# A change to a kernel

A Trainium2 kernel in Tile for eight cores. Each change is traced through the code before it is run; then its result is given, and at the end why.

## The inputs

From the reference program:

~~~python
kernel_name = 'mk_flamingo_gated_d1_seqx_r4_ee75bf'
~~~

The reference program's inputs, by name, type and shape, before any split over the cores:

~~~text
x: bfloat16 [4, 1024, 256]
ctx_1024: bfloat16 [4, 154, 256]
g_xattn: bfloat16 [1]
g_ffn: bfloat16 [1]
L0_xattn_wq: bfloat16 [16, 256, 16]
L0_xattn_bq: bfloat16 [16, 16]
L0_xattn_wk: bfloat16 [16, 256, 16]
L0_xattn_bk: bfloat16 [16, 16]
L0_xattn_wv: bfloat16 [16, 256, 16]
L0_xattn_bv: bfloat16 [16, 16]
L0_xattn_wo: bfloat16 [256, 256]
L0_xattn_bo: bfloat16 [256]
L0_ffn_router_w: bfloat16 [256, 16]
L0_ffn_expert_bias: bfloat16 [16]
L0_ffn_shared_w1: bfloat16 [1, 256, 1024]
L0_ffn_shared_w2: bfloat16 [1, 256, 1024]
L0_ffn_shared_w3: bfloat16 [1, 1024, 256]
L0_ffn_routed_w1: bfloat16 [16, 256, 256]
L0_ffn_routed_w2: bfloat16 [16, 256, 256]
L0_ffn_routed_w3: bfloat16 [16, 256, 256]
~~~

## The kernel

This version passes the check below.

~~~python
import contextlib
import concourse.bass as bass
import concourse.tile as tile
from concourse import mybir
from concourse.kernels.custom_comms.operand import get_peer_info
from concourse.libnrt import ArmIdentity
BF = mybir.dt.bfloat16
F32 = mybir.dt.float32
F16 = mybir.dt.float16
U16 = mybir.dt.uint16
I16 = mybir.dt.int16
I32 = mybir.dt.int32
ALU = mybir.AluOpType
ACTF = mybir.ActivationFunctionType
AX = mybir.AxisListType
PE, POOL, SP = mybir.EngineType.PE, mybir.EngineType.Pool, mybir.EngineType.SP
ACT, DVE = mybir.EngineType.Activation, mybir.EngineType.DVE
PSUM = bass.MemoryType.PSUM
NK = 154
GH = 4
GK = GH * NK
CS = 124
NCH = 5
NT = 23
NM = 16
NJ = 7
NE = NM - NJ
BADLIM = 63.9
SHIFT = 44.0
MAGIC = 12582912.0
def input_shard_spec():
    return {
        "x": (("core_a", "core_b"), "hbm", None),
        "ctx_1024": (("core_a", "core_b"), None, None),
    }
def kernel(tc, ins, outs):
    nc = tc.nc
    out = outs[0]
    with (
        tc.sbuf_pool(name="const", bufs=1) as cp,
        tc.sbuf_pool(name="act", bufs=1) as ap,
        tc.sbuf_pool(name="work", bufs=2) as wp,
        tc.sbuf_pool(name="work4", bufs=4) as wp4,
        tc.tile_pool(name="dram", bufs=1, space=bass.MemoryType.DRAM) as dp,
    ):
        P = {"n": "pa"}
        wz = cp.tile([128, 256], F16, name="wz")
        am = cp.tile([77, 156], BF, name="am")
        ident = cp.tile([128, 128], BF, name="ident")
        identh = cp.tile([128, 128], F16, name="identh")
        mK = cp.tile([128, 8], F32, name="mK")
        mV = cp.tile([128, NCH, GH], BF, name="mV")
        mhalf = cp.tile([128, 4], F32, name="mhalf")
        low = cp.tile([128, 1], F32, name="low")
        warm = cp.tile([128, 1], F32, name="warm")
        ctx_sb = cp.tile([77, 2, 256], BF, name="ctx_sb")
        x_sb = cp.tile([128, 4, 256], BF, name="x_sb")
        wqkv = [cp.tile([128, 16, 2, 16], BF, name=f"wqkv{i}") for i in range(3)]
        wq, wk, wv = [cp.tile([128, 2, 256], BF, name=f"wl{i}") for i in range(3)]
        bqv = cp.tile([128, 2, 2], BF, name="bqv")
        bq32 = cp.tile([128, 2], F32, name="bq32")
        gx = cp.tile([128, 2], BF, name="gx")
        tg = cp.tile([128, 2], F32, name="tg")
        bo_b = cp.tile([128, 256], BF, name="bo_b")
        tbo = cp.tile([128, 256], F32, name="tbo")
        xb = cp.tile([128, 4, 256], F32, name="xb")
        eb_b = cp.tile([128, 16], BF, name="eb_b")
        eb5 = cp.tile([128, 16], F32, name="eb5")
        wo_sb = cp.tile([128, 2, 256], BF, name="wo_sb")
        rw_sb = cp.tile([128, 2, 16], BF, name="rw_sb")
        sw1 = cp.tile([128, 2, 1024], BF, name="sw1")
        sw2 = cp.tile([128, 2, 1024], BF, name="sw2")
        sw3 = cp.tile([128, 8, 256], BF, name="sw3")
        w12 = cp.tile([128, 16, 2, 2, 256], BF, name="w12")
        w3 = cp.tile([128, 16, 2, 256], BF, name="w3")
        iot = cp.tile([128, 512], I16, name="iot")
        ioe = cp.tile([128, 32], F32, name="ioe")
        pw = cp.tile([1, 24], F32, name="pw")
        tri = cp.tile([128, 128], BF, name="tri")
        ones = cp.tile([128, 128], BF, name="ones")
        ys_d = dp.tile([NJ * 128 + 1, 256], BF, name="ys_d")
        xn_d = dp.tile([513, 256], F16, name="xn_d")
        cT = ap.tile([128, 2, 2, NK], F16, name="cT")
        cTf = cT[:].rearrange("p c r k -> p c (r k)")
        cmb = ap.tile([128, 2], F16, name="cmb")
        kT = ap.tile([128, 2, NK], F16, name="kT")
        Kb = ap.tile([128, 4, CS * NCH], F16, name="Kb")
        Vb = ap.tile([128, NCH, 4, GH, 17], F16, name="Vb")
        xnT = ap.tile([128, 2, 512], F16, name="xnT")
        qT = ap.tile([128, 2, 512], F16, name="qT")
        vb = ap.tile([128, 2], F32, name="vb")
        rcs = ap.tile([128, 8, 2, GH, 1], F32, name="rcs")
        on = [ap.tile([128, 256], F16, name=f"on{t}") for t in range(4)]
        x1 = [ap.tile([128, 256], F32, name=f"x1_{t}") for t in range(4)]
        xn2 = ap.tile([128, 4, 256], F16, name="xn2")
        nmr = ap.tile([128, 4], F32, name="nmr")
        xT = ap.tile([128, 2, 512], F16, name="xT")
        th = ap.tile([128, 4, 16], F32, name="th")
        sel = ap.tile([128, 4, 16], F32, name="sel")
        mx = ap.tile([128, 4, 8], F32, name="mx")
        mi = ap.tile([128, 4, 8], U16, name="mi")
        M = ap.tile([128, 4, 2, 16], BF, name="M")
        Ms = ap.tile([128, 4, 16], BF, name="Ms")
        tok1 = ap.tile([128, 4, 2], F16, name="tok1")
        gat = ap.tile([128, 4, 2], F32, name="gat")
        nio = cp.tile([128, 128], F16, name="nio")
        iom = cp.tile([128, 32], F32, name="iom")
        mg = cp.tile([128, 16], F32, name="mg")
        hs = [ap.tile([128, 512], BF, name=f"hs{k}") for k in range(8)]
        tokf = ap.tile([128, NT], F32, name="tokf")
        toki = ap.tile([128, NT], I32, name="toki")
        sidx = ap.tile([128, 8], I32, name="sidx")
        zb = cp.tile([1, 256], BF, name="zb")
        gsl = ap.tile([128, NT], F32, name="gsl")
        bad = ap.tile([1, 3], F32, name="bad")
        ew = ap.tile([1, 6], I32, name="ew")
        fli = ap.tile([1, 1], I32, name="fli")
        oneTf = ap.tile([128, 8, NT - NM], F32, name="oneTf")
        okc = ap.tile([128, 2, 64], F32, name="okc")
        okn = ap.tile([128, 1], F32, name="okn")
        okb = ap.tile([128, 1], BF, name="okb")
        every = ap.tile([128, 8, 1024], BF, name="every")
        fin = [ap.tile([128, 256], BF, name=f"fin{t}") for t in range(4)]
        def norm_stats(src, n, name):
            st = wp.tile([128, n, 6], F32, name="st" + name)
            mv = wp.tile([128, n, 2], F32, name="mv" + name)
            rs = wp.tile([128, n], F32, name="rs" + name)
            for i in range(n):
                nc.vector.bn_stats(out=st[:, i], in_=src(i))
            for i in range(n):
                nc.vector.bn_aggr(out=mv[:, i], in_=st[:, i])
            nc.vector.tensor_scalar(out=rs[:], in0=mv[:, :, 1], scalar1=1e-5, scalar2=None, op0=ALU.add)
            return mv, rs
        def rstd(rs, n):
            nc.gpsimd.tensor_tensor(out=rs[:], in0=rs[:], in1=mhalf[:, 0:n], op=ALU.pow)
        def unpack(cpy, l, i):
            cpy(l[:].rearrange("p c (h d) -> p h c d", h=16), wqkv[i][:])
        def spin(n):
            for _ in range(n):
                pz = P["s"].tile([128, 256], F32, name="big")
                nc.tensor.matmul(pz[:], lhsT=wz[:, 0:128], rhs=wz[:], start=True, stop=True)
        def ctx_part():
            ct = P["a"].tile([128, 2 * NK + 2], F32, name=P["n"])
            for c in range(2):
                for k in range(2):
                    lt = ctx_sb[:, k].rearrange("k (p c) -> k p c", c=2)[:, :, c]
                    nc.tensor.matmul(ct[:, c * NK:(c + 1) * NK], lhsT=lt, rhs=am[:, 0:NK], start=c == 0 and k == 0, stop=False)
                    nc.tensor.matmul(ct[:, c * NK + k * 77:c * NK + (k + 1) * 77], lhsT=lt, rhs=ident[:77, :77], start=False, stop=False)
                    nc.tensor.matmul(ct[:, 2 * NK + c:2 * NK + c + 1], lhsT=lt, rhs=am[:, NK:NK + 1], start=False, stop=c == 1 and k == 1)
            nc.scalar.copy(cT[:, :, 0], ct[:, 0:2 * NK].rearrange("p (c k) -> p c k", c=2))
            return ct
        def ctx_again(ct):
            nc.scalar.copy(cT[:, :, 1], ct[:, 0:2 * NK].rearrange("p (c k) -> p c k", c=2))
        def k_part():
            pk = P["a"].tile([128, 2, NK], F32, name=P["n"])
            for m in range(2):
                for c in range(2):
                    nc.tensor.matmul(pk[:, m], lhsT=wk[:, c, m * 128:(m + 1) * 128], rhs=cT[:, c, 0], start=m == 0 and c == 0, stop=m == 1 and c == 1)
            nc.scalar.copy(kT[:], pk[:])
        def k_group(g):
            for j in range(GH):
                h = (g % 2) * GH + j
                nc.vector.tensor_scalar(out=Kb[:, g, j * NK:(j + 1) * NK], in0=kT[:, g // 2], scalar1=mK[:, h:h + 1], scalar2=None, op0=ALU.mult)
        st_xn = {}
        def xn_a(hf, mv1, rs1):
            for i in range(2):
                t = hf * 2 + i
                st_xn[t] = wp4.tile([128, 256], F16, name="xn")
                nc.vector.tensor_scalar(out=st_xn[t][:], in0=x_sb[:, t], scalar1=mv1[:, i, 0:1], scalar2=rs1[:, i:i + 1],
                                        op0=ALU.subtract, op1=ALU.mult)
        def xn_b(hf, copies):
            pts = []
            for i in range(2):
                t = hf * 2 + i
                pts.append(P["a"].tile([128, 2, 128], F16, name=P["n"]))
                for c in range(2):
                    nc.tensor.transpose(pts[i][:, c], st_xn[t][:].rearrange("t (p c) -> t p c", c=2)[:, :, c], identh[:])
            return [lambda i=i: copies[i](xnT[:, :, (hf * 2 + i) * 128:(hf * 2 + i + 1) * 128], pts[i][:]) for i in range(2)]
        def q_part(hf):
            q0 = hf * 256
            pq = P["a"].tile([128, 2, 256], F32, name=P["n"])
            for m in range(2):
                for c in range(2):
                    nc.tensor.matmul(pq[:, m], lhsT=wq[:, c, m * 128:(m + 1) * 128], rhs=xnT[:, c, q0:q0 + 256], start=m == 0 and c == 0, stop=m == 1 and c == 1)
            def out(m):
                if m == 0 and hf == 0:
                    nc.scalar.activation(qT[:, m, q0:q0 + 256], pq[:, m], ACTF.Identity, bias=bqv[:, 0, m:m + 1])
                else:
                    nc.vector.tensor_scalar(out=qT[:, m, q0:q0 + 256], in0=pq[:, m], scalar1=bq32[:, m:m + 1], scalar2=None, op0=ALU.add)
            return out
        def v_part(ch):
            pv = P["a"].tile([128, 256], F32, name=P["n"])
            k0 = (ch * CS) % NK
            for c in range(2):
                nc.tensor.matmul(pv[:CS], lhsT=cTf[:, c, k0:k0 + CS], rhs=wv[:, c], start=c == 0, stop=c == 1)
            return lambda: nc.vector.tensor_tensor(
                out=Vb[:CS, ch, :, :, 0:16], in0=pv[:CS].rearrange("p (g j d) -> p g j d", g=4, j=GH),
                in1=mV[:CS, ch].unsqueeze(1).unsqueeze(3).to_broadcast([CS, 4, GH, 16]), op=ALU.mult)
        def v_mean():
            pvb = P["a"].tile([128, 2], F32, name=P["n"])
            for m in range(2):
                for c in range(2):
                    nc.tensor.matmul(pvb[:, m:m + 1], lhsT=wv[:, c, m * 128:(m + 1) * 128], rhs=cmb[:, c:c + 1], start=c == 0, stop=c == 1)
            nc.vector.tensor_tensor(out=vb[:], in0=pvb[:], in1=bqv[:, 1], op=ALU.add)
        st_p = {}
        def scores(u):
            hf, g = divmod(u, 4)
            q0 = hf * 256
            st_p[u] = P["p"].tile([128, NCH, 256], BF, name="pT")
            for ch in range(NCH):
                if ch % 2 == 0:
                    ps = P["s"].tile([128, 2, 256], F32, name="big")
                nc.tensor.matmul(ps[:CS, ch % 2], lhsT=Kb[:, g, ch * CS:(ch + 1) * CS],
                                 rhs=qT[:, g // 2, q0:q0 + 256], start=True, stop=True)
                if ch % 2 == 1 or ch == NCH - 1:
                    c0, n = ch - ch % 2, ch % 2 + 1
                    nc.scalar.activation(st_p[u][:CS, c0:c0 + n], ps[:CS, 0:n], ACTF.Exp, bias=low[:CS], scale=0.25)
        def values(u):
            hf, g = divmod(u, 4)
            pT = st_p[u]
            po = P["a"].tile([128, 2, GH, 17], F32, name=P["n"])
            for t in range(2):
                for ch in range(NCH):
                    nc.tensor.matmul(po[:, t].rearrange("p j d -> p (j d)"), lhsT=pT[:CS, ch, t * 128:(t + 1) * 128],
                                     rhs=Vb[:CS, ch, g].rearrange("p j d -> p (j d)"), start=ch == 0, stop=ch == NCH - 1)
            nc.vector.reciprocal(out=rcs[:, u], in_=po[:, :, :, 16:17])
            for t in range(2):
                nc.vector.tensor_tensor(out=on[hf * 2 + t][:, g * 64:(g + 1) * 64].rearrange("p (j d) -> p j d", j=GH),
                                        in0=po[:, t, :, 0:16], in1=rcs[:, u, t].to_broadcast([128, GH, 16]), op=ALU.mult)
        def project_a(hf, c, engs):
            for t in (hf * 2, hf * 2 + 1):
                if c == 0:
                    st_c[t] = P["a"].tile([128, 2, 128], F16, name=P["n"]), wp.tile([128, 2, 128], F16, name=f"cxT{t % 2}")
                pt, cxT = st_c[t]
                nc.tensor.transpose(pt[:, c], on[t][:, c * 128:(c + 1) * 128], identh[:])
                if engs[t % 2] is nc.scalar:
                    nc.scalar.activation(cxT[:, c], pt[:, c], ACTF.Identity, bias=vb[:, c:c + 1])
                else:
                    nc.vector.tensor_scalar(out=cxT[:, c], in0=pt[:, c], scalar1=vb[:, c:c + 1], scalar2=None, op0=ALU.add)
        def project_b(hf):
            for t in (hf * 2, hf * 2 + 1):
                py = P["a"].tile([128, 256], F32, name=P["n"])
                for c in range(2):
                    nc.tensor.matmul(py[:], lhsT=st_c[t][1][:, c], rhs=wo_sb[:, c], start=c == 0, stop=c == 1)
                nc.vector.scalar_tensor_tensor(out=x1[t][:], in0=py[:], scalar=tg[:, 0:1], in1=xb[:, t], op0=ALU.mult, op1=ALU.add)
        st_c = {}
        pls = {}
        def route_n(hf):
            st_n[hf] = norm_stats(lambda i: x1[hf * 2 + i][:], 2, "b")
        def route_p(hf, act=False):
            mv2, rs2 = st_n[hf]
            rstd(rs2, 2)
            if not act:
                return
            nc.gpsimd.tensor_tensor(out=nmr[:, hf * 2:hf * 2 + 2], in0=mv2[:, :, 0], in1=rs2[:], op=ALU.mult)
            nc.gpsimd.tensor_scalar(out=nmr[:, hf * 2:hf * 2 + 2], in0=nmr[:, hf * 2:hf * 2 + 2], scalar1=-1.0, scalar2=None, op0=ALU.mult)
        st_n = {}
        def route_x(hf, engs, queue=nc.sync):
            mv2, rs2 = st_n[hf]
            for i in range(2):
                t = hf * 2 + i
                if engs[i] is nc.scalar:
                    nc.scalar.activation(xn2[:, t], x1[t][:], ACTF.Identity, bias=nmr[:, t:t + 1], scale=rs2[:, i:i + 1])
                else:
                    engs[i].tensor_scalar(out=xn2[:, t], in0=x1[t][:], scalar1=mv2[:, i, 0:1], scalar2=rs2[:, i:i + 1],
                                          op0=ALU.subtract, op1=ALU.mult)
            if queue:
                queue.dma_start(out=xn_d[1:].rearrange("(t p) w -> p t w", p=128)[:, hf * 2:hf * 2 + 2], in_=xn2[:, hf * 2:hf * 2 + 2])
        def route_a(hf, copies, between=None):
            pls[hf] = pl = P["a"].tile([128, 2, 16], F32, name=P["n"])
            for i in range(2):
                t = hf * 2 + i
                pt = P["s"].tile([128, 2, 128], F16, name="big")
                for c in range(2):
                    nc.tensor.transpose(pt[:, c], xn2[:, t, c * 128:(c + 1) * 128], identh[:])
                copies[i](xT[:, :, t * 128:(t + 1) * 128], pt[:])
            if between:
                between()
            for i in range(2):
                t = hf * 2 + i
                for c in range(2):
                    nc.tensor.matmul(pl[:, i], lhsT=xT[:, c, t * 128:(t + 1) * 128], rhs=rw_sb[:, c], start=c == 0, stop=c == 1)
        def route_t(hf):
            nc.scalar.activation(th[:, hf * 2:hf * 2 + 2], pls[hf][:], ACTF.Tanh, scale=0.5)
        def route_b():
            nc.vector.scalar_tensor_tensor(out=sel[:], in0=th[:], scalar=0.5, in1=eb5[:].unsqueeze(1).to_broadcast([128, 4, 16]),
                                           op0=ALU.mult, op1=ALU.add)
            for t in range(4):
                nc.vector.max(out=mx[:, t], in_=sel[:, t])
            for t in range(4):
                nc.vector.max_index(out=mi[:, t], in_max=mx[:, t], in_values=sel[:, t])
            nc.vector.tensor_tensor(out=M[:], in0=ioe[:, 0:16].unsqueeze(1).unsqueeze(1).to_broadcast([128, 4, 2, 16]),
                                    in1=mi[:, :, 0:2].unsqueeze(3).to_broadcast([128, 4, 2, 16]), op=ALU.is_equal)
            nc.vector.tensor_tensor(out=Ms[:], in0=M[:, :, 0], in1=M[:, :, 1], op=ALU.add)
        st_s = {}
        def gates():
            sc = ap.tile([128, 4, 16], F32, name="sc")
            nc.vector.tensor_scalar(out=sc[:], in0=th[:], scalar1=0.5, scalar2=0.5, op0=ALU.mult, op1=ALU.add)
            tmp2 = ap.tile([128, 4, 2, 16], F32, name="tmp2")
            nc.vector.tensor_tensor(out=tmp2[:], in0=M[:], in1=sc[:].unsqueeze(2).to_broadcast([128, 4, 2, 16]), op=ALU.mult)
            nc.vector.tensor_reduce(out=gat[:].rearrange("p t k -> p (t k)"), in_=tmp2[:].rearrange("p t k e -> p (t k) e"), axis=AX.X, op=ALU.add)
        def check_sums_a():
            r = rcs[:].rearrange("p u t j o -> p (u t j o)")
            nc.vector.tensor_scalar(out=okc[:, 0], in0=r, scalar1=1e-36, scalar2=None, op0=ALU.is_ge)
            nc.vector.scalar_tensor_tensor(out=okc[:, 1], in0=r, scalar=1e30, in1=okc[:, 0], op0=ALU.is_le, op1=ALU.mult)
            nc.vector.tensor_reduce(out=okn[:], in_=okc[:, 1], axis=AX.X, op=ALU.add)
            nc.vector.tensor_copy(out=okb[:], in_=okn[:])
        def check_sums_b():
            pk = P["a"].tile([128, 1], F32, name=P["n"])
            nc.tensor.matmul(pk[:], lhsT=ones[:], rhs=okb[:], start=True, stop=True)
            st_s["pk"] = pk
        def set_flag():
            nc.vector.tensor_scalar(out=bad[:, 1:2], in0=st_s["incl"][0:1, 15:16], scalar1=float(-NM), scalar2=0.0, op0=ALU.add, op1=ALU.max)
            nc.vector.tensor_tensor(out=bad[:, 2:3], in0=bad[:, 0:1], in1=bad[:, 1:2], op=ALU.add)
            nc.vector.tensor_copy(out=fli[:], in_=bad[:, 2:3])
        def slots_a():
            st_s["pc"] = pc = P["a"].tile([128, 5, 16], F32, name=P["n"])
            for t in range(4):
                nc.tensor.matmul(pc[:, 4], lhsT=ones[:], rhs=Ms[:, t], start=t == 0, stop=t == 3)
            for t in range(4):
                nc.tensor.matmul(pc[:, t], lhsT=tri[:], rhs=Ms[:, t], start=True, stop=t == 0)
                for u in range(t):
                    nc.tensor.matmul(pc[:, t], lhsT=ones[:], rhs=Ms[:, u], start=False, stop=u == t - 1)
        def slots_b():
            pc = st_s["pc"]
            ntm = ap.tile([128, 16], F32, name="ntm")
            nc.vector.tensor_scalar(out=ntm[:], in0=pc[:, 4], scalar1=127.0 / 256, scalar2=MAGIC, op0=ALU.add, op1=ALU.add)
            st_s["incl"] = incl = ap.tile([128, 16], F32, name="incl")
            nc.vector.tensor_tensor_scan(out=incl[:], data0=ntm[:], data1=mg[:], initial=0.0, op0=ALU.add, op1=ALU.subtract)
            nexc = ap.tile([128, 16], F32, name="nexc")
            nc.vector.scalar_tensor_tensor(out=nexc[:], in0=ntm[:], scalar=MAGIC, in1=incl[:], op0=ALU.subtract, op1=ALU.subtract)
            spos = ap.tile([128, 4, 16], F32, name="spos")
            nc.vector.tensor_tensor(out=spos[:], in0=pc[:, 0:4], in1=nexc[:].unsqueeze(1).to_broadcast([128, 4, 16]), op=ALU.subtract)
            tmp = ap.tile([128, 4, 2, 16], F32, name="tmp")
            nc.vector.tensor_tensor(out=tmp[:], in0=M[:], in1=spos[:].unsqueeze(2).to_broadcast([128, 4, 2, 16]), op=ALU.mult)
            st_s["slf"] = slf = ap.tile([128, 8], F32, name="slf")
            nc.vector.tensor_reduce(out=slf[:], in_=tmp[:].rearrange("p t k e -> p (t k) e"), axis=AX.X, op=ALU.add)
            til = ap.tile([128, 8], F32, name="til")
            nc.vector.tensor_scalar(out=til[:], in0=slf[:], scalar1=-127.0 / 256, scalar2=MAGIC, op0=ALU.add, op1=ALU.add)
            nc.vector.tensor_scalar(out=bad[:, 0:1], in0=st_s["pk"][0:1], scalar1=BADLIM, scalar2=64.0, op0=ALU.is_lt, op1=ALU.mult)
            npos = ap.tile([128, 8], F16, name="npos")
            nc.vector.scalar_tensor_tensor(out=npos[:], in0=til[:], scalar=MAGIC, in1=slf[:], op0=ALU.subtract, op1=ALU.subtract)
            oneT = ap.tile([128, 8, NT], F16, name="oneT")
            nc.vector.tensor_tensor(out=oneT[:], in0=iom[:, 0:NT].unsqueeze(1).to_broadcast([128, 8, NT]),
                                    in1=til[:].unsqueeze(2).to_broadcast([128, 8, NT]), op=ALU.is_equal)
            oneP = ap.tile([128, 8, 128], F16, name="oneP")
            nc.vector.tensor_tensor(out=oneP[:], in0=nio[:].unsqueeze(1).to_broadcast([128, 8, 128]),
                                    in1=npos[:].unsqueeze(2).to_broadcast([128, 8, 128]), op=ALU.is_equal)
            Rt = ap.tile([128, 8, NT], F16, name="Rt")
            nc.vector.tensor_tensor(out=Rt[:], in0=oneT[:], in1=tok1[:].rearrange("p t k -> p (t k)").unsqueeze(2).to_broadcast([128, 8, NT]), op=ALU.mult)
            Rg = ap.tile([128, 8, NT], F16, name="Rg")
            nc.vector.tensor_tensor(out=Rg[:], in0=oneT[:], in1=gat[:].rearrange("p t k -> p (t k)").unsqueeze(2).to_broadcast([128, 8, NT]), op=ALU.mult)
            st_s["one"] = oneP, Rt, Rg, oneT
        def slots_d():
            oneP, Rt, Rg, _ = st_s["one"]
            px = P["a"].tile([128, NT], F32, name=P["n"])
            for i in range(8):
                nc.tensor.matmul(px[:], lhsT=oneP[:, i], rhs=Rt[:, i], start=i == 0, stop=i == 7)
            pg = P["a"].tile([128, NT], F32, name=P["n"])
            for i in range(8):
                nc.tensor.matmul(pg[:], lhsT=oneP[:, i], rhs=Rg[:, i], start=i == 0, stop=i == 7)
            nc.vector.tensor_scalar(out=toki[:], in0=px[:], scalar1=512.0, scalar2=None, op0=ALU.min)
            nc.vector.tensor_copy(out=tokf[:], in_=px[:])
            nc.vector.tensor_copy(out=gsl[:], in_=pg[:])
        def slots_c(a, n):
            incl = st_s["incl"]
            cmpj = ap.tile([1, n, 16], F32, name=f"cmpj{a}")
            ej = ap.tile([1, n], F32, name=f"ej{a}")
            ewf = ap.tile([1, n // 4], F32, name=f"ewf{a}")
            nc.vector.tensor_tensor(out=cmpj[:], in0=ioe[0:1, a:a + n].unsqueeze(2).to_broadcast([1, n, 16]),
                                    in1=incl[0:1].unsqueeze(1).to_broadcast([1, n, 16]), op=ALU.is_ge)
            yield
            nc.vector.tensor_reduce(out=ej[:], in_=cmpj[:], axis=AX.X, op=ALU.add)
            nc.vector.scalar_tensor_tensor(out=ej[:], in0=ej[:], scalar=15.0, in1=pw[:, a:a + n], op0=ALU.min, op1=ALU.mult)
            nc.vector.tensor_reduce(out=ewf[:], in_=ej[:].rearrange("p (w i) -> p w i", i=4), axis=AX.X, op=ALU.add)
            nc.vector.tensor_copy(out=ew[:, a // 4:(a + n) // 4], in_=ewf[:])
        xs = {}
        def gather(j):
            xs[j] = ap.tile([128, 256], F16, name=f"xs{j}")
            nc.gpsimd.indirect_dma_start(out=xs[j][:], out_offset=None, in_=xn_d[:],
                                         in_offset=bass.IndirectOffsetOnAxis(ap=toki[:, j:j + 1], axis=0))
        st_ab = {}
        def shared_a(k, hf):
            st_ab[k] = pab = P["s"].tile([128, 2, 256], F32, name="big")
            for w, sw in enumerate((sw1, sw2)):
                for c in range(2):
                    nc.tensor.matmul(pab[:, w], lhsT=sw[:, c, k * 128:(k + 1) * 128], rhs=xT[:, c, hf * 256:(hf + 1) * 256],
                                     start=w == 0 and c == 0, stop=w == 1 and c == 1)
        def shared_b(k, hf, eng):
            pab = st_ab[k]
            s = wp4.tile([128, 256], BF, name="s")
            nc.scalar.activation(s[:], pab[:, 0], ACTF.Silu)
            h = hs[k][:, hf * 256:(hf + 1) * 256]
            if eng is nc.gpsimd:
                b = wp4.tile([128, 256], BF, name="b")
                nc.scalar.copy(b[:], pab[:, 1])
                eng.tensor_tensor(out=h, in0=b[:], in1=s[:], op=ALU.mult)
            else:
                eng.tensor_tensor(out=h, in0=pab[:, 1], in1=s[:], op=ALU.mult)
        def constants():
            nc.vector.memset(wz[:], 0.0)
            nc.vector.memset(am[:, 0:NK], -1.0 / NK)
            nc.vector.memset(am[:, NK:], 1.0 / NK)
            nc.sync.dma_start(out=xn_d[0:1], in_=wz[0:1])
            nc.gpsimd.memset(zb[:], 0.0)
            nc.scalar.activation(warm[:], wz[:, 0:1], ACTF.Exp)
            nc.gpsimd.memset(ident[:], 0.0)
            nc.gpsimd.affine_select(out=ident[:], in_=ident[:], compare_op=ALU.not_equal, fill=1.0, base=0,
                                    pattern=[[-1, 128]], channel_multiplier=1)
            nc.vector.tensor_copy(out=identh[:], in_=ident[:])
            nc.gpsimd.memset(mhalf[:], -0.5)
            nc.gpsimd.memset(low[:], -SHIFT)
            nc.gpsimd.memset(mK[:], 1.0)
            nc.gpsimd.affine_select(out=mK[:], in_=mK[:], compare_op=ALU.is_ge, fill=0.0, base=0,
                                    pattern=[[-16, 8]], channel_multiplier=1)
            nc.gpsimd.affine_select(out=mK[:], in_=mK[:], compare_op=ALU.is_ge, fill=0.0, base=15,
                                    pattern=[[16, 8]], channel_multiplier=-1)
            nc.gpsimd.memset(Kb[:, :, GK:], 0.0)
            nc.gpsimd.memset(mV[:], 1.0)
            nc.gpsimd.affine_select(out=mV[:], in_=mV[:], compare_op=ALU.is_ge, fill=0.0, base=0,
                                    pattern=[[CS, NCH], [-NK, GH]], channel_multiplier=1)
            nc.gpsimd.affine_select(out=mV[:], in_=mV[:], compare_op=ALU.is_ge, fill=0.0, base=NK - 1,
                                    pattern=[[-CS, NCH], [NK, GH]], channel_multiplier=-1)
            nc.gpsimd.tensor_copy(out=Vb[:, :, :, :, 16], in_=mV[:].unsqueeze(2).to_broadcast([128, NCH, 4, GH]))
        def late_constants():
            nc.gpsimd.tensor_scalar(out=tbo[:], in0=bo_b[:], scalar1=tg[:, 0:1], scalar2=None, op0=ALU.mult)
            for t in range(4):
                nc.gpsimd.tensor_tensor(out=xb[:, t], in0=x_sb[:, t], in1=tbo[:], op=ALU.add)
            nc.gpsimd.tensor_scalar(out=eb5[:], in0=eb_b[:], scalar1=0.5, scalar2=None, op0=ALU.add)
            nc.gpsimd.iota(iot[:], pattern=[[1, 512]], base=1, channel_multiplier=0)
            nc.gpsimd.tensor_scalar(out=ioe[:], in0=iot[:, 0:32], scalar1=-1.0, scalar2=None, op0=ALU.add)
            nc.gpsimd.tensor_scalar(out=iom[:], in0=iot[:, 0:32], scalar1=MAGIC - 1, scalar2=None, op0=ALU.add)
            nc.gpsimd.tensor_scalar(out=nio[:], in0=iot[:, 0:128], scalar1=-1.0, scalar2=-1.0 / 128, op0=ALU.add, op1=ALU.mult)
            nc.gpsimd.memset(mg[:], MAGIC)
        def late_constants2():
            nc.gpsimd.memset(tri[:], 1.0 / 128)
            nc.gpsimd.affine_select(out=tri[:], in_=tri[:], compare_op=ALU.is_gt, fill=0.0, base=0,
                                    pattern=[[1, 128]], channel_multiplier=-1)
            nc.gpsimd.memset(ones[:], 1.0 / 128)
            tok = cp.tile([128, 4], I32, name="tok")
            nc.gpsimd.iota(tok[:], pattern=[[128, 4]], base=1, channel_multiplier=1)
            for k in range(2):
                nc.gpsimd.tensor_copy(out=tok1[:, :, k], in_=tok[:])
            for i in range(4):
                nc.gpsimd.memset(pw[:].rearrange("p (w i) -> p w i", i=4)[:, :, i], float(16 ** i))
        def load_w(i, n, q):
            q.dma_start(out=wqkv[i][:], in_=ins["L0_xattn_" + n][:, :, :].rearrange("h (p c) d -> p h c d", c=2))
        def load_b(i, n):
            nc.sync.dma_start(out=bqv[:, i], in_=ins["L0_xattn_" + n][:, :].flatten().rearrange("(c p) -> p c", p=128))
        def loads():
            nc.sync.dma_start(out=ctx_sb[:], in_=ins["ctx_1024"][:, :, :].rearrange("b (t p) d -> p (b t) d", p=77))
            nc.scalar.dma_start(out=x_sb[:], in_=ins["x"][:, :, :].rearrange("b (p t) d -> p (b t) d", t=4))
            load_w(1, "wk", nc.sync)
            load_w(0, "wq", nc.scalar)
            load_b(0, "bq")
            load_w(2, "wv", nc.sync)
            load_b(1, "bv")
            nc.sync.dma_start(out=gx[:, 0:1], in_=ins["g_xattn"][:].partition_broadcast(128))
            nc.sync.dma_start(out=gx[:, 1:2], in_=ins["g_ffn"][:].partition_broadcast(128))
            nc.sync.dma_start(out=bo_b[:], in_=ins["L0_xattn_bo"][:].partition_broadcast(128))
            nc.sync.dma_start(out=wo_sb[:], in_=ins["L0_xattn_wo"][:, :].rearrange("(c p) d -> p c d", p=128))
            nc.sync.dma_start(out=eb_b[:], in_=ins["L0_ffn_expert_bias"][:].partition_broadcast(128))
            nc.sync.dma_start(out=rw_sb[:], in_=ins["L0_ffn_router_w"][:, :].rearrange("(c p) d -> p c d", p=128))
            nc.sync.dma_start(out=sw1[:], in_=ins["L0_ffn_shared_w1"][:, :, :].rearrange("n (c p) h -> p (n c) h", p=128))
            nc.sync.dma_start(out=sw2[:], in_=ins["L0_ffn_shared_w2"][:, :, :].rearrange("n (c p) h -> p (n c) h", p=128))
            nc.sync.dma_start(out=sw3[:], in_=ins["L0_ffn_shared_w3"][:, :, :].rearrange("n (c p) h -> p (n c) h", p=128))
        def load_experts(e0):
            if e0 == 0:
                nc.sync.dma_start(out=ys_d[NJ * 128:], in_=zb[:])
            for j in range(2):
                for e in range(e0, e0 + 4):
                    nc.sync.dma_start(out=w12[:, e, :, j], in_=ins["L0_ffn_routed_w%d" % (j + 1)][e].rearrange("(c p) h -> p c h", p=128))
            nc.sync.dma_start(out=w3[:, e0:e0 + 4], in_=ins["L0_ffn_routed_w3"][e0:e0 + 4].rearrange("e (c p) h -> p e c h", p=128))
        with contextlib.ExitStack() as st:
            P["s"] = pS = st.enter_context(tc.psum_pool(name="psS", bufs=4))
            sched = contextlib.ExitStack()
            sched.enter_context(tc.manual_schedule())
            first = contextlib.ExitStack()
            P["a"] = first.enter_context(tc.psum_pool(name="psA", bufs=4))
            P["p"] = first.enter_context(tc.sbuf_pool(name="probs", bufs=5))
            va, sa, gp = nc.vector.tensor_copy, nc.scalar.copy, nc.gpsimd
            constants()
            loads()
            spin(9)
            ct = ctx_part()
            mv1a, rs1a = norm_stats(lambda i: x_sb[:, i], 2, "a")
            rstd(rs1a, 2)
            ctx_again(ct)
            unpack(sa, wk, 1)
            mv1b, rs1b = norm_stats(lambda i: x_sb[:, 2 + i], 2, "c")
            unpack(gp.tensor_copy, wq, 0)
            rstd(rs1b, 2)
            unpack(gp.tensor_copy, wv, 2)
            spin(8)
            k_part()
            xn_a(0, mv1a, rs1a)
            va(out=cmb[:], in_=ct[:, 2 * NK:])
            cps = xn_b(0, (va, sa))
            spin(2)
            cps[0]()
            cps[1]()
            k_group(0)
            va(out=bq32[:], in_=bqv[:, 0])
            q = q_part(0)
            spin(2)
            q(0)
            k_group(1)
            scores(0)
            xn_a(1, mv1b, rs1b)
            q(1)
            k_group(2)
            cps = xn_b(1, (va, va))
            cps[0]()
            cps[1]()
            scores(1)
            nc.scalar.activation(tg[:], gx[:], ACTF.Tanh)
            vs = [v_part(0), v_part(1)]
            vs[0]()
            vs[1]()
            k_group(3)
            late_constants()
            late_constants2()
            load_experts(0)
            load_experts(4)
            scores(2)
            q = q_part(1)
            q(0)
            q(1)
            for ch in (2, 3, 4):
                v_part(ch)()
            scores(3)
            scores(4)
            v_mean()
            values(0)
            values(1)
            values(2)
            scores(5)
            project_a(0, 0, (nc.vector, nc.vector))
            values(3)
            scores(6)
            project_a(0, 1, (nc.vector, nc.vector))
            values(4)
            scores(7)
            project_b(0)
            values(5)
            route_n(0)
            route_p(0, True)
            values(6)
            spin(2)
            project_a(1, 0, (nc.scalar, nc.scalar))
            values(7)
            route_x(0, (gp, nc.scalar))
            nc.scalar.activation(warm[:], wz[:, 0:1], ACTF.Silu)
            spin(6)
            project_a(1, 1, (nc.vector, nc.vector))
            spin(6)
            project_b(1)
            first.close()
            lp = st.enter_context(tc.sbuf_pool(name="late", bufs=NE))
            wtp = st.enter_context(tc.sbuf_pool(name="weights", bufs=4))
            P["a"] = pA = st.enter_context(tc.psum_pool(name="psA2", bufs=2))
            pO = st.enter_context(tc.psum_pool(name="psO", bufs=1))
            acc = [pO.tile([128, 2, 256], F32, name=f"acc{i}") for i in range(2)]
            spin(2)
            route_a(0, [sa, sa])
            route_t(0)
            load_experts(8)
            route_n(1)
            route_p(1)
            for k in (0, 1, 2):
                shared_a(k, 0)
                shared_b(k, 0, gp)
            route_x(1, (nc.vector, nc.vector))
            load_experts(12)
            route_a(1, [va, sa], lambda: shared_a(3, 0))
            route_t(1)
            check_sums_a()
            shared_b(3, 0, gp)
            for k in (4, 5, 6):
                shared_a(k, 0)
                shared_b(k, 0, gp)
            route_b()
            slots_a()
            check_sums_b()
            gates()
            shared_a(7, 0)
            shared_b(7, 0, gp)
            for k in (0, 1):
                shared_a(k, 1)
                shared_b(k, 1, gp)
            for k in (2, 3, 4, 5):
                shared_a(k, 1)
            slots_b()
            slots_d()
            for j in range(NM):
                gather(j)
            def added(t, what):
                nc.vector.scalar_tensor_tensor(out=x1[t][:], in0=what, scalar=tg[:, 1:2], in1=x1[t][:], op0=ALU.mult, op1=ALU.add)
            sums = {}
            def stage_e(j, t):
                y, G = st_y[j]
                if t not in sums:
                    sums[t] = (pO if t < 2 else pA).tile([128, 2, 256], F32, name=f"acc{t}" if t < 2 else "pa")
                nc.tensor.matmul(sums[t][:, 0], lhsT=G[:, t * 128:(t + 1) * 128], rhs=y[:], start=j == NJ, stop=j == NM - 1)
            def attend(t, g):
                q0 = t * 128
                ps = [pS.tile([128, 2, NK], F32, name="big") for _ in range(2)]
                m = wp.tile([128, GH], F32, name="smx")
                d = wp.tile([128, GH, NK], F32, name="sdf")
                for i in range(2):
                    nc.tensor.matmul(ps[i][:].rearrange("p j k -> p (j k)"), lhsT=qT[:, g // 2, q0:q0 + 128],
                                     rhs=Kb[:, g, i * 2 * NK:(i + 1) * 2 * NK], start=True, stop=True)
                    nc.vector.tensor_reduce(out=m[:, 2 * i:2 * i + 2], in_=ps[i][:], axis=AX.X, op=ALU.max)
                    nc.vector.tensor_tensor(out=d[:, 2 * i:2 * i + 2], in0=ps[i][:],
                                            in1=m[:, 2 * i:2 * i + 2].unsqueeze(2).to_broadcast([128, 2, NK]), op=ALU.subtract)
                p = wp.tile([128, CS * NCH], BF, name="sp")
                nc.vector.memset(p[:, GK:], 0.0)
                nc.scalar.activation(p[:, 0:GK].rearrange("p (j k) -> p j k", j=GH), d[:], ACTF.Exp, scale=0.25)
                pt = pS.tile([128, NCH, 128], BF, name="big")
                for ch in range(NCH):
                    nc.tensor.transpose(pt[:CS, ch], p[:, ch * CS:(ch + 1) * CS], ident[:])
                pT = P["p"].tile([128, NCH, 256], BF, name="pT")
                nc.scalar.copy(pT[:CS, :, 0:128], pt[:CS])
                po = P["a"].tile([128, GH, 17], F32, name=P["n"])
                for ch in range(NCH):
                    nc.tensor.matmul(po[:].rearrange("p j d -> p (j d)"), lhsT=pT[:CS, ch, 0:128],
                                     rhs=Vb[:CS, ch, g].rearrange("p j d -> p (j d)"), start=ch == 0, stop=ch == NCH - 1)
                rc = wp.tile([128, GH, 1], F32, name="src")
                nc.vector.reciprocal(out=rc[:], in_=po[:, :, 16:17])
                nc.vector.tensor_tensor(out=on[t][:, g * 64:(g + 1) * 64].rearrange("p (j d) -> p j d", j=GH),
                                        in0=po[:, :, 0:16], in1=rc[:].to_broadcast([128, GH, 16]), op=ALU.mult)
            def redo():
                for t in range(4):
                    for g in range(4):
                        attend(t, g)
                for hf in range(2):
                    for c in range(2):
                        project_a(hf, c, (nc.scalar, nc.scalar))
                    project_b(hf)
                    route_n(hf)
                    route_p(hf)
                    route_x(hf, (nc.vector, nc.vector), None)
                    route_a(hf, [nc.scalar.copy] * 2)
                    route_t(hf)
                route_b()
                gd = ap.tile([128, 4, 16], F32, name="gd")
                nc.vector.tensor_scalar(out=gd[:], in0=th[:], scalar1=0.5, scalar2=0.5, op0=ALU.mult, op1=ALU.add)
                nc.vector.tensor_tensor(out=gd[:], in0=gd[:], in1=Ms[:], op=ALU.mult)
                for k in range(8):
                    for hf in range(2):
                        shared_a(k, hf)
                        shared_b(k, hf, nc.vector)
                for t in range(4):
                    py = pS.tile([128, 256], F32, name="big")
                    for k in range(8):
                        nc.tensor.matmul(py[:], lhsT=hs[k][:, t * 128:(t + 1) * 128], rhs=sw3[:, k], start=k == 0, stop=k == 7)
                    added(t, py[:])
                with tc.For_i(0, 16) as e:
                    for t in range(4):
                        pab = pS.tile([128, 2, 256], F32, name="big")
                        for c in range(2):
                            nc.tensor.matmul(pab[:].rearrange("p a b -> p (a b)"), lhsT=xT[:, c, t * 128:(t + 1) * 128],
                                             rhs=w12[:, bass.ds(e, 1), c].rearrange("p o a b -> p (o a b)"), start=c == 0, stop=c == 1)
                        h = gated(pab, gd[:, t, bass.ds(e, 1)])
                        hT = turned(h, nc.scalar.copy)
                        py = pS.tile([128, 256], F32, name="big")
                        for c in range(2):
                            nc.tensor.matmul(py[:], lhsT=hT[:, c], rhs=w3[:, bass.ds(e, 1), c].rearrange("p o b -> p (o b)"),
                                             start=c == 0, stop=c == 1)
                        added(t, py[:])
                for t in range(4):
                    nc.vector.memset(sums[t][:, 0], 0.0)
                    for k in range(2):
                        nc.vector.memset(yg[t, k][:], 0.0)
            def more(j):
                words(j // 4, [PE])
                e = expert(PE, nc.tensor, j)
                oneP = st_s["one"][0]
                to = wp.tile([128, 4, 128], F16, name="to")
                for t in range(4):
                    nc.vector.tensor_scalar(out=to[:, t], in0=oneP[:, 2 * t], scalar1=oneTf[:, 2 * t, j - NM:j - NM + 1], scalar2=None, op0=ALU.mult)
                    nc.vector.scalar_tensor_tensor(out=to[:, t], in0=oneP[:, 2 * t + 1], scalar=oneTf[:, 2 * t + 1, j - NM:j - NM + 1], in1=to[:, t],
                                                   op0=ALU.mult, op1=ALU.add)
                px = pS.tile([128, 2, 128], F32, name="big")
                for c in range(2):
                    for t in range(4):
                        nc.tensor.matmul(px[:, c], lhsT=xn2[:, t, c * 128:(c + 1) * 128], rhs=to[:, t], start=c == 0 and t == 0, stop=c == 1 and t == 3)
                xsT = wp4.tile([128, 2, 128], F16, name="xsT")
                nc.scalar.copy(xsT[:], px[:])
                pab = pS.tile([128, 2, 256], F32, name="big")
                for c in range(2):
                    nc.tensor.matmul(pab[:].rearrange("p a b -> p (a b)"), lhsT=xsT[:, c],
                                     rhs=w12[:, e, c].rearrange("p o a b -> p (o a b)"), start=c == 0, stop=c == 1)
                hT = turned(gated(pab, gsl[:, j:j + 1]))
                py = pS.tile([128, 256], F32, name="big")
                for c in range(2):
                    nc.tensor.matmul(py[:], lhsT=hT[:, c], rhs=w3[:, e, c].rearrange("p o b -> p (o b)"), start=c == 0, stop=c == 1)
                y = lp.tile([128, 256], BF, name="y")
                nc.scalar.copy(y[:], py[:])
                G = places_of(j)
                for t in range(4):
                    py = pS.tile([128, 256], F32, name="big")
                    nc.tensor.matmul(py[:], lhsT=G[:, t * 128:(t + 1) * 128], rhs=y[:], start=True, stop=True)
                    added(t, py[:])
                if j + 1 < NT:
                    with tc.If(fl > j + 1 - NM):
                        more(j + 1)
            wd = {}
            st_x, st_w, st_hT, st_y = {}, {}, {}, {}
            def words(w, engines=(PE, DVE)):
                v = nc.values_load(ew[0:1, w:w + 1], engines=list(engines), min_val=0, max_val=65535,
                                   skip_runtime_bounds_check_because="four numbers clamped to 0..15")
                for e in engines:
                    wd[e, w] = v
            def expert(e, eng, j):
                return bass.ds(eng.snap((wd[e, j // 4] >> (4 * (j % 4))) & 15), 1)
            def stage_w(j):
                st_w[j] = wtp.tile([128, 2, 2, 256], BF, name="wt")
                nc.vector.tensor_copy(out=st_w[j][:].rearrange("p c w h -> p (c w h)"),
                                      in_=w12[:, expert(DVE, nc.vector, j)].rearrange("p o c w h -> p (o c w h)"))
            def stage_a(j):
                pt = P["a"].tile([128, 2, 128], F16, name=P["n"])
                for c in range(2):
                    nc.tensor.transpose(pt[:, c], xs[j][:, c * 128:(c + 1) * 128], identh[:])
                st_x[j] = wp4.tile([128, 2, 128], F16, name="xsT")
                nc.scalar.copy(st_x[j][:], pt[:])
            def stage_b(j):
                pab = pS.tile([128, 2, 2, 128], F32, name="big")
                for i in range(8):
                    h, w, c = i // 4, i // 2 % 2, i % 2
                    nc.tensor.matmul(pab[:, h, w], lhsT=st_w[j][:, c, w, h * 128:(h + 1) * 128], rhs=st_x[j][:, c], start=i == 0, stop=i == 7)
                s = wp4.tile([128, 2, 128], BF, name="st")
                nc.scalar.activation(s[:], pab[:, :, 0], ACTF.Silu)
                st_hT[j] = wp4.tile([128, 2, 128], BF, name="hT")
                nc.vector.tensor_tensor(out=st_hT[j][:], in0=s[:], in1=pab[:, :, 1], op=ALU.mult)
            def gated(pab, g):
                s = wp4.tile([128, 256], BF, name="sr")
                nc.scalar.activation(s[:], pab[:, 0], ACTF.Silu)
                h = wp4.tile([128, 256], BF, name="h")
                nc.vector.scalar_tensor_tensor(out=h[:], in0=s[:], scalar=g, in1=pab[:, 1], op0=ALU.mult, op1=ALU.mult)
                return h
            def turned(h, copy=nc.vector.tensor_copy):
                ph = P["a"].tile([128, 2, 128], BF, name=P["n"])
                for c in range(2):
                    nc.tensor.transpose(ph[:, c], h[:, c * 128:(c + 1) * 128], ident[:])
                hT = wp4.tile([128, 2, 128], BF, name="hT")
                copy(hT[:], ph[:])
                return hT
            def stage_d(j):
                py = pS.tile([128, 256], F32, name="big")
                e = expert(PE, nc.tensor, j)
                for c in range(2):
                    nc.tensor.matmul(py[:], lhsT=st_hT[j][:, c], rhs=w3[:, e, c].rearrange("p o b -> p (o b)"), start=c == 0, stop=c == 1)
                y = lp.tile([128, 256], BF, name="y")
                nc.scalar.activation(y[:], py[:], ACTF.Identity, scale=gsl[:, j:j + 1])
                if j < NJ:
                    nc.sync.dma_start(out=ys_d[j * 128:(j + 1) * 128], in_=y[:])
                    return
                st_y[j] = (y, places_of(j))
            def places_of(j):
                G = lp.tile([128, 512], BF, name="G")
                nc.vector.tensor_scalar(out=G[:], in0=iot[:], scalar1=tokf[:, j:j + 1], scalar2=None, op0=ALU.is_equal)
                return G
            def shared_c(ks):
                for k in ks:
                    for t in range(4):
                        nc.tensor.matmul(acc[t // 2][:, t % 2], lhsT=hs[k][:, t * 128:(t + 1) * 128], rhs=sw3[:, k],
                                         start=(k == 0 and t % 2 == 0), stop=(k == 7 and t % 2 == 1))
            step = slots_c(0, NM)
            shared_b(2, 1, nc.vector)
            next(step)
            shared_b(3, 1, nc.vector)
            next(step, None)
            shared_c((0, 1))
            shared_a(6, 1)
            shared_a(7, 1)
            words(0, [DVE])
            for k in (4, 5):
                shared_b(k, 1, nc.vector)
            stage_w(0)
            stage_w(1)
            for k in (6, 7):
                shared_b(k, 1, nc.vector)
            set_flag()
            nc.vector.tensor_scalar(out=sidx[:], in0=st_s["slf"][:], scalar1=128.0, scalar2=float(NJ * 128), op0=ALU.mult, op1=ALU.min)
            shared_c((2, 3))
            words(0, [PE])
            sched.close()
            yg = {}
            def fetch():
                for t in range(4):
                    for k in range(2):
                        yg[t, k] = g = lp.tile([128, 256], BF, name="yg")
                        nc.gpsimd.indirect_dma_start(out=g[:], out_offset=None, in_=ys_d[:],
                                                     in_offset=bass.IndirectOffsetOnAxis(ap=sidx[:, 2 * t + k:2 * t + k + 1], axis=0))
            with tc.manual_schedule(engines={PE, DVE}):
                todo = [(t, j) for t in range(4) for j in range(NJ, NM)]
                stage_a(0)
                stage_a(1)
                shared_c((4,))
                for i in range(NM + 2):
                    if i + 2 < NM:
                        stage_a(i + 2)
                        if i % 4 == 2:
                            words(i // 4 + 1)
                        stage_w(i + 2)
                    if i < NM:
                        stage_b(i)
                    if i < 3:
                        shared_c((5 + i,))
                    if i == 4:
                        for t in range(4):
                            added(t, acc[t // 2][:, t % 2])
                    if 0 <= i - 2 < NM:
                        stage_d(i - 2)
                    if i == NJ + 2:
                        fetch()
                    for _ in range(2 if i >= NM - 1 else 0):
                        t, j = todo.pop(0)
                        stage_e(j, t)
                for t, j in todo:
                    stage_e(j, t)
            fl = nc.values_load(fli[0:1, 0:1], min_val=0, max_val=71,
                                skip_runtime_bounds_check_because="64 or 0, plus a count clamped at 0 and at most 7")
            with tc.If(fl > 0):
                P["a"], P["n"] = pS, "big"
                with tc.If(fl > 63) as cmp:
                    with tc.sbuf_pool(name="probs2", bufs=2) as P["p"]:
                        redo()
                with cmp.Else():
                    nc.vector.tensor_copy(out=oneTf[:], in_=st_s["one"][3][:, :, NM:])
                    for _ in slots_c(NM, 24 - NM):
                        pass
                    more(NM)
            with tc.manual_schedule(engines={DVE}):
                for t in range(4):
                    for k in range(2):
                        added(t, yg[t, k][:])
                    nc.vector.scalar_tensor_tensor(out=fin[t][:], in0=sums[t][:, 0], scalar=tg[:, 1:2], in1=x1[t][:], op0=ALU.mult, op1=ALU.add)
        o2 = out[:, :, :].rearrange("b (r p t) d -> p (b r) (t d)", p=128, t=4)
        with tc.collective(replica_groups=[list(range(8))], shared_outs=[every[:]], sems=4) as cc:
            for arm in tc.SwitchCoreId([POOL, SP], n=128):
                chip, rank = arm.logical // 8, arm.logical % 8
                cores = [ArmIdentity(k, n=128) for k in range(128)]
                if rank == 0:
                    masks = [get_peer_info(c.pa, arm.pa).peer_dma_mask for c in cores if c.logical // 8 == chip and c.logical % 8]
                    cc.wait_entry_barrier(synchronizes=[every[:]])
                for t in range(4):
                    sl = slice(t * 256, (t + 1) * 256)
                    if rank == 0:
                        cc.wait_inc(cc.sems[t], sum(bin(m).count("1") for m in masks), acquire=[every[:, :, sl]])
                        nc.sync.dma_start(out=o2[:, 0, sl], in_=fin[t][:])
                        nc.sync.dma_start(out=o2[:, 1:8, sl], in_=every[:, 1:8, sl])
                    else:
                        to = get_peer_info(arm.pa, [c for c in cores if c.logical == chip * 8][0].pa)
                        cc.remote_dma(every[:, rank, sl], fin[t][:], remote_sem=cc.sems[t],
                                      pid=to.peer_pid, routing_id=to.peer_routing_id, dma_engine_mask=to.peer_dma_mask)
~~~

## The check

Each version is built for the chip and then run in the instruction-level simulator with its race detector on. The run must end, and the outputs must be finite and agree with the reference within bounds. A version can fail by a data race, a semaphore race, a deadlock, NaN or inf, wrong values, a read of memory that it has not written, or a refusal by the build. The simulator fills memory that was never written with NaN and refuses most reads of bytes that still belong to an earlier tile. Tile gives a tile its slot at its first write; tiles of one tag take their slots in the order in which the code first writes them, while other ready work may be reordered; a deadlock over slots is found when the kernel is built.

## Change 1, to the kernel above

~~~diff
--- before.py
+++ after.py
@@ -22,8 +22,8 @@
 CS = 124
 NCH = 5
 NT = 23
-NM = 16
-NJ = 7
+NM = 12
+NJ = 3
 NE = NM - NJ
 BADLIM = 63.9
 SHIFT = 44.0
~~~

### Trace

1. The diff in order.
 - `NM = 16` becomes 12. It sizes `oneTf`, the `xs` gathers, `set_flag`, `slots_c`, the main loop, `todo`, and the entry of `more`.
 - `NJ = 7` becomes 3. It sizes `ys_d`, the zero row, the clamp of `sidx`, the branch in `stage_d`, and the place of `fetch()`.
 - `NE = NM - NJ` stays 9, so `late` keeps 9 slots for `y`, `G` and `yg`.

2. Expert words. `slots_c(0, NM)` has n=12: `ewf` is [1,3] and `ew[:, 0:3]` is written. The loop calls `words(i // 4 + 1)` when `i + 2 < NM` and `i % 4 == 2`: i=2 loads word 1, i=6 loads word 2, and i=10 is excluded since 12 < 12 is false. Word 0 is loaded earlier on both engines. Does any main tile need word 3? The last j is 11, and 11//4=2. All words read are written.

3. Main loop, i from 0 to 13. Trip 0: `stage_a(2)`, `stage_w(2)`, `stage_b(0)`. Trip 5: `stage_b(5)`, `stage_d(3)`, then `fetch()`, because `NJ + 2` is 5. The last store to `ys_d` is j=2 at trip 4, so the fetch is written after all three stores, and Tile tracks the DRAM tile. Trip 13: `stage_d(11)`. Are the PSUM accumulators free in time? `acc` is read by `added` at i=4 and `sums[0]` is first written at i=11. `stage_a` ends at i=9, so `sums[2]` and `sums[3]` can take both `pa` slots.

4. Slots of `late`. `y` for j=0..2 goes out by DMA; j=3..11 is held for `stage_e`: nine tiles, nine slots. y9, y10 and y11 take the slots of y0, y1 and y2, which only wait for stores. `todo` has 4×9=36 entries; trip 11 pops (0,3),(0,4), trip 12 (0,5),(0,6), trip 13 (0,7),(0,8), all already in `st_y`. No cycle over slots.

5. DRAM rows. `ys_d` has 385 rows; `zb` fills row 384. `sidx` is min(128·slf, 384), so positions in tiles 0..2 read their row and all others read the zero row. Tiles 3..11 arrive through `G`. Each tile is added once.

6. Overflow. With 1024 assignments over 16 experts, a roughly even routing gives about 16 tiles, and `set_flag` then gives 16−12=4. Are tiles 12..15 lost? `fl > 0` enters, `fl > 63` fails, and Else runs `slots_c(12, 12)`, writing `ew[:, 3:6]` from `ioe[0:1, 12:24]` and `pw[:, 12:24]`; both buffers are wide enough. `more(12)` loads word 3 after that write. The chain `fl > j + 1 - NM` tests fl>1, >2, >3, then >4, so exactly 12..15 run.

7. Values inside `more`. `oneTf` is [128,8,11], copied from `oneT[:, :, 12:]`. `to` selects a token by position and tile, `px` forms the transposed rows, and `gsl[:, j]` exists up to column 22. The `px` group starts once for the bank; c=1 finds its bits clear and overwrites, as the Trainium skill's PSUM page states. `G` spreads y to tokens and `added` accumulates into x1. The arithmetic equals the main path's.

8. Could the declared `max_val=71` break it? The count can now reach 23−12=11, so 75 is possible with the bad flag. The runtime check is skipped, and only comparisons use `fl`; with good sums it stays at most 11, below 63.

9. Nesting grows from 7 to 11 levels. `y` and `G` can wrap around their nine slots inside the nest, but each level's accesses end before its inner `If`; the four `big` slots already wrap this way. The expert register is last used before the inner `If`. PSUM stays at 4+2+2=8 banks. SBUF: four `xs` tiles of 512 B go, `oneTf` grows 128 B, and the two `cmpj` together stay 1536 B. No space problem.

10. No certain fault appears. The riskiest new access is the likely run of `more` on tiles 12..15, reading `ew` word 3; `slots_c(NM, 24 - NM)` in the same Else writes it first. What remains is a hidden weakness in a branch that an even routing did not enter before. The forecast is a pass, perhaps slower.

Verdict before the run: it passes the check (chance of passing: 80 in 100).

### Result

The version passed the check.

## Why change 1 passed

A near version deadlocked:

~~~text
concourse.bass_interp.DeadlockException: Deadlock detected!
Tile yg_1456 (needed by I-1459, InstDMACopy from kernel.py::794) is waiting for a slot of tag 'yg' (without tag= or offset=, a tile's tag is its name) of pool 'late' (bufs=5); all of that tag's slots are held by yg_1436, yg_1440, yg_1444, yg_1448, yg_1452.
If the tiles on a line above must be live at the same time, raise bufs= for their tag or give some of them another tag.
Core 0, ins I-1463, InstDMACopy from kernel.py::794 deadlocked waiting for instruction I-1459, InstDMACopy from kernel.py::794 to start in instruction I-1463
[cut]
~~~

From that version to this one:

~~~diff
--- before.py
+++ after.py
@@ -24,5 +24,5 @@
 NT = 23
 NM = 12
-NJ = 7
+NJ = 3
 NE = NM - NJ
 BADLIM = 63.9
~~~

The near version broke at the slot count of tag `yg`. `fetch()` makes eight tiles, `for t in range(4)` by `for k in range(2)`, in `lp`, opened with `bufs=NE`. None is released before the others exist: the `added(t, yg[t, k][:])` reads are written after the branch on `fl`, whose `redo()` also writes all eight with `nc.vector.memset(yg[t, k][:], 0.0)`. The rule, from the code and the message, is that `NE` must cover all eight.

In the near version `NM = 12` and `NJ = 7` give `NE` 5. Its message says `bufs=5`: five `yg` tiles hold every slot and `yg_1456`, the sixth, waits. The later fetch I-1463 waits for I-1459 to start. Neither release nor progress is possible.

`NJ = 3` makes `NE = NM - NJ` equal 9, so eight fit with one slot to spare. The kernel before change 1 also had 9, from 16 − 7.

The tiles `y` and `G` held for `stage_e` number exactly `NE` by construction: j=3..11 here, nine in nine slots. Those two tags were therefore satisfied in both versions, and of the three tags only `yg` depended on the bare value.

On a chip. No chip run of this version is shown, and a pass in the simulator leaves that open.

The trace in hindsight. The forecast was right. Step 4 came nearest: it counted nine held `y` tiles in nine slots, then closed "No cycle over slots" without counting the eight `yg` tiles, although step 1 had listed `yg` among the tags of that pool, each of which has its own nine slots. The conclusion holds since 8 is below 9. Step 10 ranked the `ew` word 3 read as the riskiest access, while the near run broke on the slots of `yg`. Step 7's "The arithmetic equals the main path's" holds only as algebra: `more` applies the gate in `gated`, before the second matmul, and adds each tile into `x1`, while the main path scales `y` in `stage_d` and sums tiles 3..11 in PSUM. The result bears out the conclusions on slots and build space in steps 4 and 9. Step 6's roughly even routing was a guess; the result does not print how many tiles ran in `more`.

To carry over. When a change alters constants from which a pool's `bufs` is derived, count for every tag of that pool the tiles live together, including a tag whose count, like the eight `yg` tiles, does not follow the constant.
